# A change to a kernel

A Trainium2 kernel in raw Bass. Each change is traced through the code before it is run; then its result is given, and at the end why.

## The inputs

The reference program's inputs, by name, type and shape:

~~~text
x: float32 [128, 128, 128]
adj: float32 [128, 128, 128]
nodemask: float32 [128, 128]
L0_gnn_W1: float32 [5, 128, 256]
L0_gnn_b1: float32 [5, 256]
L0_gnn_W2: float32 [5, 256, 128]
L0_gnn_b2: float32 [5, 128]
L0_gnn_fusion_w: float32 [5]
L0_ffn_Wg: float32 [8, 128]
L0_ffn_bg: float32 [8]
L0_ffn_W1: float32 [8, 512, 128]
L0_ffn_b1: float32 [8, 512]
L0_ffn_W2: float32 [8, 128, 512]
L0_ffn_b2: float32 [8, 128]
L1_gnn_W: float32 [128, 128]
L1_gnn_b: float32 [128]
L1_ffn_sW1: float32 [128, 128]
L1_ffn_sb1: float32 [128]
L1_ffn_sW2: float32 [128, 128]
L1_ffn_sb2: float32 [128]
L1_ffn_sW3: float32 [128, 128]
L1_ffn_sb3: float32 [128]
L1_ffn_eW1: float32 [4, 128, 128]
L1_ffn_eb1: float32 [4, 128]
L1_ffn_eW2: float32 [4, 128, 64]
L1_ffn_eb2: float32 [4, 64]
L1_ffn_eW3: float32 [4, 64, 128]
L1_ffn_eb3: float32 [4, 128]
L1_ffn_gW: float32 [128, 4]
L1_ffn_gb: float32 [4]
~~~

## The kernel

This version passes the check below. Parts that the changes do not touch are left out, as marked.

~~~python
import numpy as np
import concourse.bass as bass
from concourse import mybir
from contextlib import ExitStack
F32 = mybir.dt.float32
F16 = mybir.dt.float16
F32R = mybir.dt.float32r
I32 = mybir.dt.int32
ALU = mybir.AluOpType
ACT = mybir.ActivationFunctionType
AX = mybir.AxisListType
P = 128
B = 128
N = P
D = P
R = 4
W = R * P
GROUPS = [list(range(25)), [0, 1, 2, 3, 4, 5, 6, 7, 8], [0, 9, 10, 11, 12, 13, 14], [6, 7, 8, 12, 13, 14],
          [3, 4, 5, 9, 10, 11]]
GN = [len(g) for g in GROUPS]
GPT = [P // n for n in GN]
GB = [-(-(-(-B // k)) // R) for k in GPT]
GOFF = [sum(GN[:g]) for g in range(len(GROUPS))]
GR = sum(GN)
NGB = sum(GB)
GHID = 256
E0 = 8
H0 = 512
HC = H0 // P
TILE = 512
NT = (2 * B * N + E0 * (TILE - 1)) // TILE
NTP = NT + NT % 2
NCOL = NTP * R
EW = HC * P + HC * D + HC + 2
E1 = 4
KV = 97
GWID = GHID + 2 * D + 2 + D
BIG = -3.0e38
def consts():
    i = np.arange(P)
    ident = np.eye(P, dtype=np.float32)
# ... lines 42 to 45 left out
    before = (i[:, None] < i[None, :]).astype(np.float32)
# ... lines 47 to 51 left out
        np.broadcast_to(np.arange(P, dtype=np.float32), (P, P)),
# ... lines 53 to 57 left out
        np.broadcast_to(np.arange(P, dtype=np.float32), (P, P)),
# ... lines 59 to 66 left out
CF_W = CF_J + NTP
CH_U, CH_1, CH_I, CH_H = 0, P, 2 * P, 3 * P
CH_W = 3 * P + NCOL
def build(nc, x_tok, x_grp, a_grp, w_grp, fus, wg, bg, w_exp, a_t, w_gcn, b_gcn, mask_t,
          w_s, b_s, e_w1, e_w2, e_w3, b_e, b_out, gw, gb, cf_d, ch_d, sel_d, selp_d, out):
    xln_d = nc.dram_tensor("xln_scratch", (B * N, D), F32, kind="Internal").ap()
    y_d = nc.dram_tensor("expert_rows_scratch", (NTP * TILE, D), F32, kind="Internal").ap()
    c_d = [nc.dram_tensor(f"group_rows_scratch{g}", (GB[g] * R * GPT[g] * GN[g], D), F32, kind="Internal").ap()
           for g in range(len(GROUPS))]
    top = ExitStack()
    with top:
        def alloc(ctx, name, shape, dt=F32):
            return ctx.enter_context(nc.sbuf_tensor(name, shape, dt))
        def bank(ctx, name, shape, dt=F32):
            return ctx.enter_context(nc.psum_tensor(name, shape, dt))
        def sem(name):
            return top.enter_context(nc.semaphore(name))
        def pair(name):
            return [sem(name + "_even"), sem(name + "_odd")]
        def turns(eng, n, body):
            body(0, 0, True, False)
            body(0, 1, True, True)
            with eng.Fori(2, n - 1, 2) as i:
                body(i, 0, True, True)
                body(i, 1, True, True)
            body(n, 0, False, True)
        def turns3(eng, n, body):
            body(0, 0, True, False, False)
            body(0, 1, True, True, False)
            with eng.Fori(2, n - 1, 2) as i:
                body(i, 0, True, True, True)
                body(i, 1, True, True, True)
            body(n, 0, False, True, True)
            body(n, 1, False, False, True)
# ... lines 101 to 104 left out
        ident = cf[:, CF_ID:CF_ID + P]
# ... lines 106 to 112 left out
        with ExitStack() as ctx:
# ... lines 114 to 171 left out
            with nc.Block() as block:
# ... lines 173 to 177 left out
                    def load(j):
                        sp.dma_start(xg[j % 2][:, :, :], x_grp[j]).then_inc(loaded[j % 2], 16)
                        sp.dma_start(ag[j % 2][:, :, :], a_grp[j]).then_inc(loaded[j % 2], 16)
                        sp.dma_start(wj[j % 2][:, :], w_grp[j]).then_inc(loaded[j % 2], 16)
# ... lines 182 to 204 left out
                @block.gpsimd
                def _(pool):
                    nc.gpsimd.memset(mhalf[:, :], -0.5).then_inc(half_set, 1)
                    pool.wait_ge(half_set, 1)
                    with pool.Fori(0, NGB - 1, 2) as i:
                        for p in range(2):
                            pool.wait_ge(pre_ready, i + p + 1)
                            nc.gpsimd.tensor_tensor(root[p][:, :], pre[p][:, :], mhalf[:, :], ALU.pow)\
                              .then_inc(root_done, 1)
# ... lines 214 to 238 left out
                def _(pe):
                    def body(i, p, front, back):
                        j = i + p
                        q = 1 - p
                        if front:
                            pe.wait_ge(a_ready, j + 1)
                            for k in range(R):
                                last = nc.tensor.matmul(p_deg[:, k:k + 1], ag[p][:, k, :], ones[:, :],
# ... lines 247 to 284 left out
                def _(dve):
# ... lines 286 to 302 left out
                    def body(i, p, front, back):
                        j = i + p
                        q = 1 - p
                        if front:
                            dve.wait_ge(loaded[p], 24 * i + 48)
                            nc.vector.tensor_tensor(ag[p][:, :, :], ag[p][:, :, :],
                                                    ident.unsqueeze(1).to_broadcast([P, R, P]), ALU.add)\
                              .then_inc(a_ready, 1)
                            for k in range(R):
                                last = nc.vector.bn_stats(st[p][:, k, :], xg[p][:, k, :])
# ... lines 313 to 366 left out
        with ExitStack() as ctx:
# ... lines 368 to 378 left out
            NB = B // R
# ... lines 380 to 391 left out
            with nc.Block() as block:
                @block.sync
                def _(sp):
                    sp.dma_start(sel[:, :], sel_d).then_inc(c_loaded, 16)
                    sp.dma_start(wgt[:, :], wg).then_inc(c_loaded, 16)
                    def load(j, p):
                        for g in range(len(GROUPS)):
                            src = c_d[g][0:B * GN[g], :].rearrange("(b n) d -> n b d", n=GN[g])
                            sp.dma_start(ct[p][GOFF[g]:GOFF[g] + GN[g], :, :], src[:, bass.ds(R * j, R), :])\
                              .then_inc(loaded[p], 16)
                    def store(j, p):
                        sp.wait_ge(xl_ready, j + 1)
                        sp.dma_start(xln_d.rearrange("(b n) d -> n b d", n=N)[:, bass.ds(R * j, R), :],
                                     xl[p][:, :, :]).then_inc(stored[p], 16)
# ... lines 406 to 414 left out
                    for p in range(2):
                        sp.wait_ge(stored[p], 8 * NB + 1)
                @block.gpsimd
                def _(pool):
                    with pool.Fori(0, NB - 1, 2) as i:
                        for p in range(2):
                            pool.wait_ge(pre_ready, i + p + 1)
                            nc.gpsimd.tensor_tensor(root[p][:, :], pre[p][:, :], mhalf[:, 0:R], ALU.pow)\
                              .then_inc(root_done, 1)
                @block.scalar
                def _(act):
                    def body(i, p, front, back):
                        j = i + p
                        if back:
                            act.wait_ge(t_done, j)
                            nc.scalar.activation(xt[1 - p][:, :], p_t[:, :, :].rearrange("p r d -> p (r d)"), ACT.Copy)\
                              .then_inc(xt_ready, 1)
                    turns(act, NB, body)
                @block.tensor
                def _(pe):
                    def body(i, p, front, back):
# ... lines 436 to 444 left out
                        if back:
                            pe.wait_ge(xl_ready, j)
                            for k in range(R):
                                last = nc.tensor.transpose(p_t[:, k, :], xl[q][:, k, :], ident)
                            last.then_inc(t_done, 1)
                            pe.wait_ge(xt_ready, j)
# ... lines 451 to 454 left out
                    pe.wait_ge(c_loaded, 32)
                    turns(pe, NB, body)
                @block.vector
                def _(dve):
                    dve.sem_inc(stored[0], 1)
                    dve.sem_inc(stored[1], 1)
                    def body(i, p, front, back):
# ... lines 462 to 475 left out
                        if front:
# ... lines 477 to 487 left out
                            nc.vector.tensor_scalar(pre[p][:, :], mv[p][:, :, 1], 1e-5, None, ALU.add)\
                              .then_inc(pre_ready, 1)
                    turns(dve, NB, body)
        with ExitStack() as ctx:
            lg = alloc(ctx, "lg", [P, B, E0])
# ... lines 493 to 539 left out
            with nc.Block() as block:
                @block.sync
                def _(sp):
                    sp.dma_start(bgs[:, :], bg).then_inc(c_loaded, 16)
                @block.gpsimd
                def _(pool):
                    nc.gpsimd.memset(zero[:, :], 0.0).then_inc(zero_set, 1)
                @block.scalar
                def _(act):
                    act.wait_ge(dif_ready, 1)
                    nc.scalar.activation(dif[:, :], dif[:, :], ACT.Exp).then_inc(exp_done, 1)
# ... lines 551 to 582 left out
                def _(dve):
                    count = [0]
                    def step(ins):
                        count[0] += 1
                        ins.then_inc(s, 1)
                        dve.wait_ge(s, count[0])
                    pri = cf[:, CF_PRI:CF_PRI + E0].unsqueeze(1).to_broadcast([P, B, E0])
                    flat = lambda t: t[:, :, :].rearrange("p b e -> p (b e)")
                    dve.wait_ge(c_loaded, 16)
                    h = B // 2
                    nc.vector.tensor_tensor(lg[:, 0:h, :], p_lg[:, 0:h * E0].rearrange("p (b e) -> p b e", e=E0),
                                            bgs[:, :].unsqueeze(1).to_broadcast([P, h, E0]), ALU.add)
                    step(nc.vector.tensor_tensor(lg[:, h:B, :],
                                                 p_lg[:, h * E0:B * E0].rearrange("p (b e) -> p b e", e=E0),
                                                 bgs[:, :].unsqueeze(1).to_broadcast([P, h, E0]), ALU.add))
                    src = lg
                    for k in range(2):
                        step(nc.vector.tensor_reduce(top_s[k][:, :], src[:, :, :], AX.X, ALU.max))
                        step(nc.vector.tensor_tensor(wide[:, :, :], src[:, :, :],
                                                     top_s[k][:, :].unsqueeze(2).to_broadcast([P, B, E0]),
                                                     ALU.is_equal))
                        step(nc.vector.tensor_tensor(wide[:, :, :], wide[:, :, :], pri, ALU.mult))
                        step(nc.vector.tensor_reduce(pm[:, :], wide[:, :, :], AX.X, ALU.max))
                        step(nc.vector.tensor_tensor(mask[k][:, :, :], wide[:, :, :],
                                                     pm[:, :].unsqueeze(2).to_broadcast([P, B, E0]), ALU.is_equal))
                        if k == 0:
                            step(nc.vector.scalar_tensor_tensor(flat(lg), flat(mask[0]), BIG, flat(lg),
# ... lines 610 to 615 left out
                    nc.vector.tensor_copy(tot[:, :], p_tot[:, 0:E0]).then_inc(tot_ready, 1)
                    nc.vector.tensor_tensor(tu[:, :, :], p_tot[:, 0:E0].unsqueeze(2).to_broadcast([P, E0, B]),
                                            ch[:, CH_U:CH_U + P].unsqueeze(1).to_broadcast([P, E0, B]), ALU.mult)\
                      .then_inc(tu_ready, 1)
                    dve.wait_ge(cnt_done, 1)
# ... lines 621 to 623 left out
                    step(nc.vector.tensor_copy(ntl[:, :], cnt_i[:, :]))
                    step(nc.vector.tensor_tensor(b8[:, :, :], ntl[:, :].unsqueeze(1).to_broadcast([P, E0, E0]),
                                                 cf[:, CF_B8:CF_B8 + E0 * E0].rearrange("p (a b) -> p a b", b=E0),
                                                 ALU.mult))
# ... lines 628 to 630 left out
                    step(nc.vector.tensor_tensor(tge[:, :, :],
                                                 cf[:, CF_J:CF_J + NTP].unsqueeze(2).to_broadcast([P, NTP, E0]),
                                                 end[:, :].unsqueeze(1).to_broadcast([P, NTP, E0]), ALU.is_ge))
                    step(nc.vector.tensor_reduce(tex[:, :], tge[:, :, :], AX.X, ALU.add))
                    step(nc.vector.tensor_scalar(texp[:, :], tex[:, :], float(E0 - 1), None, ALU.min))
                    for hb in range(2):
                        dve.wait_ge(rank_done, hb + 1)
                        e = slice(hb * E0 // 2, (hb + 1) * E0 // 2)
                        step(nc.vector.tensor_tensor(posf[:, e, :], p_rank[:, e, :],
                                                     base_r[:, e].unsqueeze(2).to_broadcast([P, E0 // 2, B]), ALU.add))
                    for k in range(2):
                        step(nc.vector.tensor_tensor(wide[:, :, :], mask[k][:, :, :],
# ... lines 643 to 656 left out
                    def one_hots(j, p):
                        for k in range(2):
                            m = 2 * p + k
                            nc.vector.tensor_scalar(lp[m][:, :], iota, lo_f[:, k, bass.ds(j, 1)],
                                                    cf[:, CF_P:CF_P + 1], ALU.is_equal, ALU.mult)
                            nc.vector.tensor_scalar(lt[m][:, :], iota, lo_f[:, k, bass.ds(j, 1)],
                                                    cf[:, bass.ds(j + CF_T, 1)], ALU.is_equal, ALU.mult)
                            last = nc.vector.tensor_scalar(hh[m][:, :], iota_h, hi_f[:, k, bass.ds(j, 1)], None,
                                                           ALU.is_equal)
                        last.then_inc(hot_ready, 1)
# ... lines 667 to 677 left out
        with ExitStack() as ctx:
# ... lines 679 to 686 left out
            p_x = bank(ctx, "p_ex", [P, R, D])
            p_h = [bank(ctx, f"p_eh{c}", [P, W]) for c in range(HC)]
            p_y = [bank(ctx, f"p_ey{p}", [P, W]) for p in range(2)]
            p_yo = bank(ctx, "p_eyo", [P, R, D])
# ... lines 691 to 694 left out
            wc_ready = sem("e_wc_ready")
            gathered = pair("e_gathered")
            idx_ready = sem("e_idx_ready")
            x_done = sem("e_x_done")
# ... lines 699 to 706 left out
            with nc.Block() as block:
                @block.sync
                def _(sp):
                    sp.dma_start(wall[:, :, :], w_exp).then_inc(w_loaded, 16)
                    dst = y_d.rearrange("(t p) d -> p t d", p=P)
                    with sp.Fori(0, NTP - 1, 2) as i:
                        for p in range(2):
                            sp.wait_ge(yo_ready, i + p + 1)
                            sp.dma_start(dst[:, bass.ds((i + p) * R, R), :], yo[p][:, :, :]).then_inc(stored[p], 16)
                    for p in range(2):
                        sp.wait_ge(stored[p], 8 * NTP + 1)
                @block.gpsimd
                def _(pool):
                    def gather(j, p):
                        nc.gpsimd.tensor_copy(idx[p][:, :], ids[:, bass.ds(j * R, R)]).then_inc(idx_ready, 1)
                        pool.wait_ge(idx_ready, j + 1)
                        pool.sem_inc(passed, 1)
                        for k in range(R):
                            pool.indirect_dma_start(
                                out=xg[p][:, k, :], out_offset=None, in_=xln_d,
                                in_offset=bass.IndirectOffsetOnAxis(ap=idx[p][:, k:k + 1], axis=0))\
                                .then_inc(gathered[p], 16)
                    gather(0, 0)
                    gather(1, 1)
                    with pool.Fori(2, NTP - 1, 2) as i:
                        for p in range(2):
                            pool.wait_ge(x_done, i + p - 1)
                            gather(i + p, p)
                @block.scalar
                def _(act):
                    def evacuate(j, p):
                        act.wait_ge(x_done, j + 1)
                        nc.scalar.activation(xt[p][:, :], p_x[:, :, :].rearrange("p r d -> p (r d)"), ACT.Copy)\
                          .then_inc(xt_ready, 1)
                    def hidden(j, p):
                        for c in range(HC):
                            act.wait_ge(h_done, HC * j + c + 1)
                            nc.scalar.activation(ht[p][:, c, :], p_h[c][:, :], ACT.Relu,
                                                 bias=wc[p][:, CB1 + c:CB1 + c + 1]).then_inc(ht_ready, 1)
                    evacuate(0, 0)
# ... lines 747 to 754 left out
                def _(pe):
                    def transpose_x(j, p, half):
                        pe.wait_ge(gathered[p], half * 16 * R + 16 * R)
                        for k in range(R):
                            last = nc.tensor.transpose(p_x[:, k, :], xg[p][:, k, :], ident)
                        last.then_inc(x_done, 1)
                    def up(j, p, c):
                        nc.tensor.matmul(p_h[c][:, :], w1(p, c), xt[p][:, :], start=True, stop=True).then_inc(h_done, 1)
                    def down(j, p, c):
                        pe.wait_ge(ht_ready, HC * j + c + 1)
                        last = nc.tensor.matmul(p_y[p][:, :], w2(p, c), ht[p][:, c, :], start=(c == 0),
                                                stop=(c == HC - 1))
                        if c == HC - 1:
                            last.then_inc(y_done, 1)
                    def transpose_y(j, p):
                        pe.wait_ge(yt_ready, j + 1)
                        for k in range(R):
                            last = nc.tensor.transpose(p_yo[:, k, :], yt[p][:, k * P:(k + 1) * P], ident)
                        last.then_inc(yo_done, 1)
                    def turn(i, p, after, before):
# ... lines 775 to 783 left out
                        if after:
                            if isinstance(i, int):
                                transpose_x(j + 1, 1 - p, (j + 1) // 2)
                            else:
                                pe.wait_ge(gathered[1 - p], (i + 2 * p) * (8 * R) + 16 * R)
                                for k in range(R):
                                    last = nc.tensor.transpose(p_x[:, k, :], xg[1 - p][:, k, :], ident)
                                last.then_inc(x_done, 1)
                        down(j, p, 2)
# ... lines 793 to 808 left out
                    def take(j, p):
                        e = dve.value_load(texp[0:1, bass.ds(j, 1)], min_val=0, max_val=E0 - 1)
                        nc.vector.tensor_copy(wc[p][:, :], wall[:, bass.ds(e, 1), :].rearrange("p a w -> p (a w)"))\
                          .then_inc(wc_ready, 1)
                    def rows(i, p):
                        j = i + p
                        dve.wait_ge(y_done, j + 1)
                        nc.vector.tensor_scalar(yt[p][:, :], p_y[p][:, :], wc[p][:, CB1 + HC:CB1 + HC + 1], None,
                                                ALU.add).then_inc(yt_ready, 1)
                    def turned(i, p):
                        j = i + p
                        dve.wait_ge(yo_done, j + 1)
                        dve.wait_ge(stored[p], 8 * i + 1)
                        nc.vector.tensor_copy(yo[p][:, :, :], p_yo[:, :, :]).then_inc(yo_ready, 1)
# ... lines 823 to 834 left out
        with ExitStack() as ctx:
            NB = B // R
            wgcn = alloc(ctx, "wgcn", [P, D])
            bgcn = alloc(ctx, "bgcn", [P, D])
            maskt = alloc(ctx, "maskt", [P, B])
            ws = alloc(ctx, "ws", [P, 3 * P])
            bs = alloc(ctx, "bs", [P, 2])
            w1 = alloc(ctx, "w1", [P, E1, P])
            w2 = alloc(ctx, "w2", [P, E1, P // 2])
            w3 = alloc(ctx, "w3", [P, 2, D])
            be = alloc(ctx, "be", [P, E1 + 2])
            vraw = alloc(ctx, "vraw", [KV, R, D])
            vout = alloc(ctx, "vout", [KV, R, D], F32R)
# ... lines 848 to 851 left out
            ones = alloc(ctx, "ones_l", [P, 1])
            at = [alloc(ctx, f"at{p}", [P, R, P]) for p in range(2)]
            yg = [alloc(ctx, f"yg{p}", [P, 2, R, D]) for p in range(2)]
            idx = [alloc(ctx, f"idx{p}", [P, 2, R], I32) for p in range(2)]
# ... lines 856 to 866 left out
            gr = alloc(ctx, "gr", [P, R, D])
            hs = [alloc(ctx, f"hs{k}", [P, W]) for k in range(2)]
            he = [alloc(ctx, f"he{e}", [P, W]) for e in range(E1)]
            rp = [alloc(ctx, f"rp{k}", [P, W]) for k in range(2)]
            rc = [alloc(ctx, f"rc{k}", [P, W]) for k in range(2)]
# ... lines 872 to 876 left out
            sv = [alloc(ctx, f"sv{k}", [P, R]) for k in range(8)]
            p_h = [bank(ctx, f"p_lh{k}", [P, W]) for k in range(2)]
            p_t = bank(ctx, "p_lt", [P, R, D])
            p_hl = bank(ctx, "p_hl", [P, R, D])
# ... lines 881 to 884 left out
            LG, CT = 16, P
# ... lines 886 to 889 left out
            cw_s = sem("l_cw_s")
            a_loaded = pair("l_a_loaded")
            gathered = pair("l_gathered")
            idx_ready = sem("l_idx_ready")
            a_ready = sem("l_a_ready")
            x2_ready = sem("l_x2_ready")
            deg_done = sem("l_deg_done")
# ... lines 897 to 902 left out
            weigh = sem("l_weigh_steps")
            sx = sem("l_router_steps")
            xn_ready = [sem(f"l_xn_ready{k}") for k in range(2)]
            t_done = sem("l_t_done")
            x3t_ready = sem("l_x3t_ready")
            x4t_ready = sem("l_x4t_ready")
            hl_done = sem("l_hl_done")
            gg_ready = sem("l_gg_ready")
            ag_done = sem("l_ag_done")
            gr_ready = sem("l_gr_ready")
            lg_done = sem("l_lg_done")
            d_ready = sem("l_d_ready")
            exp_done = sem("l_exp_done")
            cw_ready = sem("l_cw_ready")
            ct_done = sem("l_ct_done")
            cwt_ready = sem("l_cwt_ready")
            cb_done = sem("l_cb_done")
            h_done = sem("l_h_done")
            h_ready = sem("l_h_ready")
            rc_ready = sem("l_rc_ready")
            out_done = sem("l_out_done")
            out_ready = sem("l_out_ready")
            stored = pair("l_stored")
            NC = 13
            with nc.Block() as block:
                @block.sync
                def _(sp):
                    def load(j, p):
                        sp.dma_start(at[p][:, :, :], a_t[:, bass.ds(R * j, R), :]).then_inc(a_loaded[p], 16)
                    def store(j, p):
                        sp.wait_ge(out_ready, j + 2)
                        sp.dma_start(out.rearrange("b n d -> n b d")[:, bass.ds(R * j, R), :], outx[p][:, :, :])\
                          .then_inc(stored[p], 16)
                    load(0, 0)
                    load(1, 1)
                    for dst, src in ((wgcn[:, :], w_gcn), (bgcn[:, :], b_gcn), (maskt[:, :], mask_t),
                                     (ws[:, :], w_s), (bs[:, :], b_s), (w1[:, :, :], e_w1), (w2[:, :, :], e_w2),
                                     (w3[:, :, :], e_w3), (be[:, :], b_e), (vraw[:, :, :], b_out),
                                     (gws[:, :], gw), (gbs[:, :], gb), (selraw[:, :, :, :], selp_d)):
                        sp.dma_start(dst, src).then_inc(c_loaded, 16)
                    sp.wait_ge(ag_done, 1)
                    load(2, 0)
                    with sp.Fori(0, NB - 5, 2) as i:
                        for p in range(2):
                            sp.wait_ge(ag_done, i + p + 2)
                            load(i + p + 3, 1 - p)
                            store(i + p, p)
                    sp.wait_ge(ag_done, NB - 2)
                    load(NB - 1, 1)
                    for j in range(NB - 4, NB):
                        store(j, j % 2)
                    for p in range(2):
                        sp.wait_ge(stored[p], 8 * NB + 1)
                @block.gpsimd
                def _(pool):
                    def gather(j, p):
                        nc.gpsimd.tensor_copy(idx[p][:, :, :], pos_i[:, :, bass.ds(R * j, R)]).then_inc(idx_ready, 1)
                        pool.wait_ge(idx_ready, j + 1)
                        pool.sem_inc(passed, 1)
                        for c in range(2):
                            for k in range(R):
                                pool.indirect_dma_start(
                                    out=yg[p][:, c, k, :], out_offset=None, in_=y_d,
                                    in_offset=bass.IndirectOffsetOnAxis(ap=idx[p][:, c, k:k + 1], axis=0))\
                                    .then_inc(gathered[p], 16)
                    def roots(n, k):
                        pool.wait_ge(pre_ready[k], n)
                        w = (2 - k) * R
                        nc.gpsimd.tensor_tensor(root[k][:, 0:w], pre[k][:, 0:w], mhalf[:, 0:w], ALU.pow)\
                          .then_inc(root_done[k], 1)
                    gather(0, 0)
                    gather(1, 1)
                    roots(1, 0)
                    pool.wait_ge(x2_ready, 2)
                    gather(2, 0)
                    with pool.Fori(1, NB - 4, 2) as i:
                        for p in range(2):
                            j = i + p
                            roots(j, 1)
                            roots(j + 1, 0)
                            pool.wait_ge(x2_ready, 2 * j + 2)
                            gather(j + 2, 1 - p)
                    roots(NB - 3, 1)
                    roots(NB - 2, 0)
                    pool.wait_ge(x2_ready, 2 * (NB - 3) + 2)
                    gather(NB - 1, 1)
                    for j in (NB - 2, NB - 1):
                        roots(j, 1)
                        roots(j + 1, 0)
                    roots(NB, 1)
                @block.scalar
                def _(act):
                    act.sem_inc(stored[0], 1)
                    act.sem_inc(stored[1], 1)
                    act.wait_ge(c_loaded, 16 * NC)
                    act.wait_ge(set_, 2)
                    def relu(c, u, dst, bias):
                        act.wait_ge(h_done, 8 * c + u + 1)
                        nc.scalar.activation(dst, p_h[u % 2][:, :], ACT.Relu, bias=bias).then_inc(h_ready, 1)
                    def normalise(j, k, scale):
                        act.wait_ge(nb_ready[k], j + 1)
                        act.sem_inc(passed, 1)
                        for r in range(R):
                            last = nc.scalar.activation(
                                xn[k][:, r, :], xtok[:, bass.ds(R * j + r, 1), :].rearrange("p a d -> p (a d)"),
                                ACT.Identity, scale=scale[:, r:r + 1], bias=nb[k][:, r:r + 1])
                        last.then_inc(xn_ready[k], 1)
                    def body(i, p, first, middle, back):
                        j = i + p
                        if middle:
                            act.wait_ge(t_done, 2 * j - 1)
                            nc.scalar.activation(x3t[:, :], flat(p_t), ACT.Copy).then_inc(x3t_ready, 1)
                        if back:
                            relu(j - 2, 0, he[0][:, :], be[:, 0:1])
                            act.wait_ge(d_ready, 2 * j - 3)
                            nc.scalar.activation(sm[1][:, :, :], sm[1][:, :, :], ACT.Exp).then_inc(exp_done, 1)
                            relu(j - 2, 1, he[1][:, :], be[:, 1:2])
                            relu(j - 2, 2, he[2][:, :], be[:, 2:3])
                        if middle:
                            act.wait_ge(ag_done, j)
                            for k in range(R):
                                last = nc.scalar.activation(gr[:, k, :], p_ag[:, k, :], ACT.Relu, scale=dm[:, k:k + 1])
                            last.then_inc(gr_ready, 1)
                        if back:
                            act.wait_ge(d_ready, 2 * j - 2)
                            nc.scalar.activation(sv[4][:, :], sv[4][:, :], ACT.Exp).then_inc(exp_done, 1)
                            relu(j - 2, 3, he[3][:, :], be[:, 3:4])
                            relu(j - 2, 4, hs[0][:, :], bs[:, 0:1])
                            relu(j - 2, 5, rp[0][:, :], be[:, E1:E1 + 1])
                            relu(j - 2, 6, rp[1][:, :], be[:, E1 + 1:E1 + 2])
                            act.wait_ge(ct_done, j - 1)
                            nc.scalar.activation(cwt[0:3 * R * E1, :], p_sm[0:3 * R * E1, CT:CT + P], ACT.Copy)\
                              .then_inc(cwt_ready, 1)
                            relu(j - 2, 7, hs[1][:, :], bs[:, 1:2])
                        if middle:
                            normalise(j - 1, 1, root[1])
                            act.wait_ge(t_done, 2 * j)
                            nc.scalar.activation(x4t[:, :], flat(p_t), ACT.Copy).then_inc(x4t_ready, 1)
                        if first:
                            normalise(j, 0, rd)
                    turns3(act, NB, body)
                @block.tensor
                def _(pe):
                    def product(c, u, mms):
                        pe.wait_ge(h_ready, 8 * c + u + 1)
                        for dst, lhs, rhs in mms:
                            last = nc.tensor.matmul(dst, lhs, rhs, start=True, stop=True)
                        last.then_inc(h_done, 1)
                    def spread(dst, pair_):
                        for k in range(R):
                            last = nc.tensor.matmul(dst[:, k, :], selp[:, k, pair_, :], cwt[0:2 * R * E1, :],
                                                    start=True, stop=True)
                        last.then_inc(cb_done, 1)
                    def up(c, e):
                        product(c, e, [(p_h[e % 2][:, :], w1[:, e, :], x4t[:, :])])
                    def second(c, u, pair_):
                        a = 2 * pair_
                        product(c, u, [(p_h[u % 2][0:64, :], w2[:, a, :], he[a][:, :]),
                                       (p_h[u % 2][64:128, :], w2[:, a + 1, :], he[a + 1][:, :])])
                    def body(i, p, first, middle, back):
                        j = i + p
                        c = j - 2
                        q = 1 - p
                        if middle:
                            pe.wait_ge(xn_ready[0], j)
                            for k in range(R):
                                last = nc.tensor.transpose(p_t[:, k, :], xn[0][:, k, :], ident)
                            last.then_inc(t_done, 1)
                        if back:
                            up(c, 0)
                        if middle:
                            pe.wait_ge(x3t_ready, j)
                            for k in range(R):
                                last = nc.tensor.matmul(p_hl[:, k, :], x3t[:, k * P:(k + 1) * P], wgcn[:, :],
                                                        start=True, stop=True)
                            last.then_inc(hl_done, 1)
                        if first:
                            pe.wait_ge(a_ready, j + 1)
                            for k in range(R):
                                last = nc.tensor.matmul(p_sm[:, k:k + 1], at[p][:, k, :], ones[:, :],
                                                        start=True, stop=True)
                            last.then_inc(deg_done, 1)
                        if back:
                            up(c, 1)
                            up(c, 2)
                        if middle:
                            pe.wait_ge(gg_ready, j)
                            for k in range(R):
                                last = nc.tensor.matmul(p_ag[:, k, :], at[q][:, k, :], gg[:, k, :],
                                                        start=True, stop=True)
                            last.then_inc(ag_done, 1)
                        if back:
                            up(c, 3)
                            product(c, 4, [(p_h[0][:, :], ws[:, 0:P], x4t[:, :])])
                        if back:
                            second(c, 5, 0)
                            second(c, 6, 1)
                            pe.wait_ge(cw_ready, j - 1)
                            nc.tensor.transpose(p_sm[:, CT:CT + P],
                                                cws[:, :, :, :].rearrange("p c r e -> p (c r e)").bitcast(F32),
                                                ident).then_inc(ct_done, 1)
                            product(c, 7, [(p_h[1][:, :], ws[:, P:2 * P], hs[0][:, :])])
                            pe.wait_ge(cwt_ready, j - 1)
                            spread(p_cb, 0)
                            spread(p_hl, 1)
                            pe.wait_ge(out_ready, c + 1)
                            nc.tensor.matmul(flat(p_out), cwt[:, :], flat(vout), start=True, stop=False)
                            pe.wait_ge(h_ready, 8 * c + 10)
                            for k in range(R):
                                nc.tensor.matmul(p_out[:, k, :], hs[1][:, k * P:(k + 1) * P], ws[:, 2 * P:3 * P],
                                                 start=False, stop=False)
                        if middle:
                            pe.wait_ge(xn_ready[1], j)
                            for k in range(R):
                                last = nc.tensor.transpose(p_t[:, k, :], xn[1][:, k, :], ident)
                            last.then_inc(t_done, 1)
                        if back:
                            for u in range(2):
                                pe.wait_ge(rc_ready, 2 * c + u + 1)
                                for k in range(R):
# ... lines 1123 to 1132 left out
                    pe.wait_ge(c_loaded, 16 * NC)
                    turns3(pe, NB, body)
                @block.vector
                def _(dve):
                    dve.sem_inc(h_ready, 2)
                    dve.sem_inc(out_ready, 1)
                    nc.vector.memset(ones[:, :], 1.0).then_inc(set_, 1)
                    nc.vector.memset(outx[1][:, 0, :], 1.0)
                    nc.vector.memset(outx[0][:, 0, :], 0.0).then_inc(v_s, 1)
                    dve.wait_ge(v_s, 1)
                    nc.vector.tensor_copy(cwt[:, :], outx[1][0:KV, 0, :])
                    nc.vector.tensor_copy(cws[:, :, :, :].rearrange("p c r e -> p (c r e)"), outx[0][:, 0, :])\
                      .then_inc(set_, 1)
                    dve.wait_ge(c_loaded, 16 * NC)
                    nc.vector.tensor_copy(selp[:, :, :, :], selraw[:, :, :, :])
                    nc.vector.tensor_copy(vout[:, :, :], vraw[:, :, :]).then_inc(v_s, 1)
                    dve.wait_ge(v_s, 2)
                    for a, b in ((32, 64), (96, 97)):
                        hi = vout[a:b, :, :].bitcast(F32)
                        nc.vector.tensor_tensor(vout[a:b, :, :], vraw[a:b, :, :], hi, ALU.subtract)\
                          .then_inc(set_, 1)
                    SX = 17
                    pri = cf[:, CF_PRI + E0 - E1:CF_PRI + E0].unsqueeze(1).to_broadcast([P, R, E1])
                    over = lambda v: v[:, :].unsqueeze(2).to_broadcast([P, R, E1])
                    row = lambda j, r: xtok[:, bass.ds(R * j + r, 1), :].rearrange("p a d -> p (a d)")
                    def largest(src, v):
                        return nc.vector.tensor_reduce(v[:, :], src[:, :, :], AX.X, ALU.max)
                    def same(dst, src, v):
                        return nc.vector.tensor_tensor(dst[:, :, :], src[:, :, :], over(v), ALU.is_equal)
                    def times(dst, src, w):
                        return nc.vector.tensor_tensor(dst[:, :, :], src[:, :, :], w, ALU.mult)
                    def body(i, p, first, middle, back):
                        j = i + p
                        b = j - 1
                        def router(ins):
                            ins.then_inc(sx, 1)
                        def after(n):
                            dve.wait_ge(sx, SX * (j - 2) + n)
                        def choice(c, r):
                            ins = nc.vector.scalar_tensor_tensor(row(j, r), yg[p][:, c, r, :],
                                                                 prob[:, c, bass.ds(R * j + r, 1)], row(j, r),
                                                                 ALU.mult, ALU.add)
                            if r == R - 1:
                                ins.then_inc(x2_ready, 1)
                        def gcn_rows(r):
                            ins = nc.vector.scalar_tensor_tensor(gg[:, r, :], bgcn[:, :],
                                                                 root[0][:, R + r:R + r + 1], p_hl[:, r, :],
                                                                 ALU.mult, ALU.add)
                            if r == R - 1:
                                ins.then_inc(gg_ready, 1)
                        def stats(n, k, r):
                            ins = nc.vector.bn_stats(st[k][:, r, :], row(n, r))
                            if r == R - 1:
                                ins.then_inc(ln[k], 1)
                        if back:
                            dve.wait_ge(lg_done, j - 1)
                            router(nc.vector.tensor_tensor(sm[0][:, :, :],
                                                           p_sm[:, LG:LG + R * E1].rearrange("p (r e) -> p r e", e=E1),
                                                           gbs[:, :].unsqueeze(1).to_broadcast([P, R, E1]), ALU.add))
                        if first:
                            dve.wait_ge(a_loaded[p], 8 * i + 16)
                            nc.vector.tensor_tensor(at[p][:, :, :], at[p][:, :, :],
                                                    ident.unsqueeze(1).to_broadcast([P, R, P]), ALU.add)\
                              .then_inc(a_ready, 1)
                        if back:
                            after(1)
                            router(largest(sm[0], sv[0]))
                        if first:
                            dve.wait_ge(gathered[p], 64 * i + 128)
                            choice(0, 0)
                        if back:
                            after(2)
                            nc.vector.tensor_tensor(sm[1][:, :, :], sm[0][:, :, :], over(sv[0]), ALU.subtract)\
                              .then_inc(d_ready, 1)
                        if first:
                            choice(0, 1)
                            choice(0, 2)
                        if middle:
                            dve.wait_ge(hl_done, j)
                            gcn_rows(0)
                            gcn_rows(1)
                        if back:
                            dve.wait_ge(exp_done, 2 * j - 3)
                            router(nc.vector.tensor_reduce(sv[1][:, :], sm[1][:, :, :], AX.X, ALU.add))
                        if middle:
                            gcn_rows(2)
                        if back:
                            after(3)
                            router(nc.vector.reciprocal(sv[1][:, :], sv[1][:, :]))
                        if middle:
                            gcn_rows(3)
                        if back:
                            after(4)
                            router(times(sm[2], sm[1], over(sv[1])))
                        if first:
                            choice(0, 3)
                        if back:
                            after(5)
                            router(largest(sm[2], sv[2]))
                        if first:
                            dve.wait_ge(deg_done, j + 1)
                            nc.vector.tensor_scalar(pre[0][:, R:2 * R], p_sm[:, 0:R], 1e-8, None, ALU.add)
                            dve.wait_ge(x2_ready, 2 * j + 1)
                            choice(1, 0)
                        if back:
                            after(6)
                            router(same(sm[4], sm[2], sv[2]))
                        if first:
                            choice(1, 1)
                        if back:
                            after(7)
                            router(times(sm[4], sm[4], pri))
                        if first:
                            choice(1, 2)
                        if back:
                            after(8)
                            router(largest(sm[4], sv[7]))
                        if first:
                            choice(1, 3)
                        if back:
                            after(9)
# ... lines 1254 to 1366 left out
                        if back:
                            dve.wait_ge(out_done, j - 1)
                            dve.wait_ge(stored[p], 8 * i - 15)
                            nc.vector.tensor_tensor(outx[p][:, :, :], xtok[:, bass.ds(R * (j - 2), R), :],
                                                    p_out[:, :, :], ALU.add).then_inc(out_ready, 1)
                    turns3(dve, NB, body)
def layout(x, adj, nodemask, L0_gnn_W1, L0_gnn_b1, L0_gnn_W2, L0_gnn_b2, L0_gnn_fusion_w, L0_ffn_Wg, L0_ffn_bg,
           L0_ffn_W1, L0_ffn_b1, L0_ffn_W2, L0_ffn_b2, L1_gnn_W, L1_gnn_b, L1_ffn_sW1, L1_ffn_sb1, L1_ffn_sW2,
# ... lines 1375 to 1400 left out
        np.zeros((P, E0, 1), f)], axis=2)
# ... lines 1402 to 1419 left out
def kernel(**inputs):
    import concourse.bacc as bacc
    from concourse.bass_utils import run_bass_kernel_spmd
    nc = bacc.Bacc("TRN2", target_bir_lowering=False, num_devices=1)
    arrays, args = {}, []
    for name, a in layout(**{k: np.asarray(v) for k, v in inputs.items()}).items():
        arrays["in_" + name] = np.ascontiguousarray(a)
        args.append(nc.dram_tensor("in_" + name, a.shape, mybir.dt.from_np(a.dtype), kind="ExternalInput").ap())
    out = nc.dram_tensor("out_0", (B, N, D), F32, kind="ExternalOutput").ap()
    build(nc, *args, out)
    r = run_bass_kernel_spmd(nc, [arrays], core_ids=[0])
    return r.results[0]["out_0"]
~~~

## The check

Each version is built for the chip and then run in the instruction-level simulator with its race detector on. The run must end, and the outputs must be finite and agree with the reference within bounds. A version can fail by a data race, a semaphore race, a deadlock, NaN or inf, wrong values, a read of memory that it has not written, or a refusal by the build. The simulator fills memory that was never written with NaN and refuses most reads of bytes that still belong to an earlier tile. The race detector takes semaphore waits and drains, with what follows from them, as order. Queue order serves between TensorE's matmuls and transposes, except in the row-tile case below; on another engine it does not order a compute instruction's write after an earlier compute instruction's read, whatever the distance. It also counts as data races, when nothing orders them, two engines on one PSUM bank and 32-partition quadrant, reads included; two matmuls from different row tiles of one tiling mode into one bank and quadrant; and two Pool instructions in which different Q7 cores both read or both write the same 16 partitions, the cores being counted from each operand's start partition. A wait on an engine's compute instruction covers its earlier compute instructions. Most reads of SBUF or PSUM bytes last written under another tensor's name are refused, padding included.

## Change 1, to the kernel above

~~~diff
--- before.py
+++ after.py
@@ -965,27 +965,37 @@
                                     out=yg[p][:, c, k, :], out_offset=None, in_=y_d,
                                     in_offset=bass.IndirectOffsetOnAxis(ap=idx[p][:, c, k:k + 1], axis=0))\
                                     .then_inc(gathered[p], 16)
+                    def plus_one(j, p, n):
+                        pool.wait_ge(a_loaded[p], n)
+                        nc.gpsimd.tensor_tensor(at[p][:, :, :], at[p][:, :, :],
+                                                ident.unsqueeze(1).to_broadcast([P, R, P]), ALU.add)\
+                          .then_inc(a_ready, 1)
                     def roots(n, k):
                         pool.wait_ge(pre_ready[k], n)
                         w = (2 - k) * R
                         nc.gpsimd.tensor_tensor(root[k][:, 0:w], pre[k][:, 0:w], mhalf[:, 0:w], ALU.pow)\
                           .then_inc(root_done[k], 1)
                     gather(0, 0)
+                    plus_one(0, 0, 16)
                     gather(1, 1)
+                    plus_one(1, 1, 16)
                     roots(1, 0)
                     pool.wait_ge(x2_ready, 2)
                     gather(2, 0)
                     with pool.Fori(1, NB - 4, 2) as i:
                         for p in range(2):
                             j = i + p
+                            plus_one(j + 1, p, 8 * i + 24)
                             roots(j, 1)
                             roots(j + 1, 0)
                             pool.wait_ge(x2_ready, 2 * j + 2)
                             gather(j + 2, 1 - p)
+                    plus_one(NB - 2, 0, 8 * NB)
                     roots(NB - 3, 1)
                     roots(NB - 2, 0)
                     pool.wait_ge(x2_ready, 2 * (NB - 3) + 2)
                     gather(NB - 1, 1)
+                    plus_one(NB - 1, 1, 8 * NB)
                     for j in (NB - 2, NB - 1):
                         roots(j, 1)
                         roots(j + 1, 0)
@@ -1024,16 +1034,16 @@
                                 last = nc.scalar.activation(gr[:, k, :], p_ag[:, k, :], ACT.Relu, scale=dm[:, k:k + 1])
                             last.then_inc(gr_ready, 1)
                         if back:
+                            relu(j - 2, 3, he[3][:, :], be[:, 3:4])
                             act.wait_ge(d_ready, 2 * j - 2)
                             nc.scalar.activation(sv[4][:, :], sv[4][:, :], ACT.Exp).then_inc(exp_done, 1)
-                            relu(j - 2, 3, he[3][:, :], be[:, 3:4])
                             relu(j - 2, 4, hs[0][:, :], bs[:, 0:1])
                             relu(j - 2, 5, rp[0][:, :], be[:, E1:E1 + 1])
                             relu(j - 2, 6, rp[1][:, :], be[:, E1 + 1:E1 + 2])
+                            relu(j - 2, 7, hs[1][:, :], bs[:, 1:2])
                             act.wait_ge(ct_done, j - 1)
                             nc.scalar.activation(cwt[0:3 * R * E1, :], p_sm[0:3 * R * E1, CT:CT + P], ACT.Copy)\
                               .then_inc(cwt_ready, 1)
-                            relu(j - 2, 7, hs[1][:, :], bs[:, 1:2])
                         if middle:
                             normalise(j - 1, 1, root[1])
                             act.wait_ge(t_done, 2 * j)
@@ -1097,11 +1107,11 @@
                         if back:
                             second(c, 5, 0)
                             second(c, 6, 1)
+                            product(c, 7, [(p_h[1][:, :], ws[:, P:2 * P], hs[0][:, :])])
                             pe.wait_ge(cw_ready, j - 1)
                             nc.tensor.transpose(p_sm[:, CT:CT + P],
                                                 cws[:, :, :, :].rearrange("p c r e -> p (c r e)").bitcast(F32),
                                                 ident).then_inc(ct_done, 1)
-                            product(c, 7, [(p_h[1][:, :], ws[:, P:2 * P], hs[0][:, :])])
                             pe.wait_ge(cwt_ready, j - 1)
                             spread(p_cb, 0)
                             spread(p_hl, 1)
@@ -1190,22 +1200,18 @@
                                                            p_sm[:, LG:LG + R * E1].rearrange("p (r e) -> p r e", e=E1),
                                                            gbs[:, :].unsqueeze(1).to_broadcast([P, R, E1]), ALU.add))
                         if first:
-                            dve.wait_ge(a_loaded[p], 8 * i + 16)
-                            nc.vector.tensor_tensor(at[p][:, :, :], at[p][:, :, :],
-                                                    ident.unsqueeze(1).to_broadcast([P, R, P]), ALU.add)\
-                              .then_inc(a_ready, 1)
+                            dve.wait_ge(gathered[p], 64 * i + 128)
+                            choice(0, 0)
                         if back:
                             after(1)
                             router(largest(sm[0], sv[0]))
                         if first:
-                            dve.wait_ge(gathered[p], 64 * i + 128)
-                            choice(0, 0)
+                            choice(0, 1)
                         if back:
                             after(2)
                             nc.vector.tensor_tensor(sm[1][:, :, :], sm[0][:, :, :], over(sv[0]), ALU.subtract)\
                               .then_inc(d_ready, 1)
                         if first:
-                            choice(0, 1)
                             choice(0, 2)
                         if middle:
                             dve.wait_ge(hl_done, j)
~~~

### Trace

1. The hunks, in the diff's order.
- Pool: new `plus_one(j, p, n)` waits on `a_loaded[p]`, does `at[p] += ident` in place and increments `a_ready`. It is called for tiles 0 and 1, tile j+1 in the loop, and tiles NB-2 and NB-1.
- ACT: `relu(.,3)` moves ahead of the `d_ready` wait and second Exp. `relu(.,7)` (reads `p_h[1]`, writes `hs[1]`) moves ahead of the `ct_done` wait and the `cwt` copy.
- PE: `product(c, 7)` (writes `p_h[1]`, reads `hs[0]`) moves ahead of the `cw_ready` wait and the `p_sm` transpose.
- DVE: the add into `at[p]` leaves with its wait on `a_loaded[p]` and its `a_ready` increment. `choice(0,0)` and `choice(0,1)` move one slot earlier.

2. Counts of `plus_one`, with NB = 32. SP loads tile t into `at[t%2]`, so tile t needs `a_loaded[t%2] >= 16*(t//2+1)`.
- Tiles 0 and 1 need 16, as written.
- `Fori(1, 28, 2)` gives i = 1..27. At i=1, p=0 the tile is 2 in slot 0, with wait 32. At p=1 the tile is 3 in slot 1, with wait 32.
- At i=13 the tiles are 14 and 15, with wait 128 = 16·8. At i=27 they are 28 and 29, with wait 240 = 16·15.
- The tail has tile 30 in slot 0 and tile 31 in slot 1, with wait 256 = 16·16.
- `a_ready` rises 32 times in tile order, from Pool alone, so PE's `a_ready >= j+1` still names tile j.

3. Can different loads meet one `a_loaded[p]` wait? The load of tile t+2 waits on `ag_done >= t+1`. That is the aggregation of tile t at PE turn t+1, after PE waited for `a_ready >= t+1`. Pool has therefore passed the wait for t and finished its write. One DMA is in flight per slot, and the overwrite of `at` is ordered behind Pool's write and PE's reads.

4. Operands and neighbours on Pool. `at[p]` and `ident` are fp32 in SBUF, start at partition 0 and span 128 partitions, so each Q7 core touches its own 16. No PSUM is involved. `at[p]` is first written by the DMA under that name. `ident` is a slice of `cf`, whose load is left out; it belongs to a block ahead of this one, and earlier phases already read it. The neighbours `gather` and `roots` use `idx`, `pos_i`, `yg`, `y_d`, `pre`, `root` and `mhalf`, with no shared bytes. Successive `plus_one` calls alternate slots, and the same slot is chained through step 3.

5. Does Pool's new wait close a cycle? `plus_one(j+1)` needs load j+1, which needs `ag_done >= j`, given in PE turn j.
- That needs `gg_ready >= j` from DVE turn j's `gcn_rows`, which reads `root[0]` from `roots(j,0)`. Pool issued that in the previous half-trip.
- Ahead of `gcn_rows`, DVE turn j waits for `gathered` of tile j, issued two half-trips earlier. `roots(j,1)` now sits behind `plus_one(j+1)`.
- ACT consumes `root[1]` in `normalise(j-1, 1)` late in turn j. PE waits `xn_ready[1] >= j` late in turn j, after the `p_ag` matmuls. `ag_done` j therefore does not depend on `roots(j,1)`.
- SP order per half-trip is: wait `ag_done >= j'+2`, load j'+3, `store(j')` waiting `out_ready >= j'+2`. Load j+1 thus stands behind `store(j-3)`, which needs `out_ready >= j-1`. That is the preset 1 plus tile j-3's output at the end of DVE turn j-1. It needs `out_done` from PE turn j-1, behind `xn_ready[1] >= j-1` and so `roots(j-1,1)`, already issued.
- Prologue: `plus_one(1,1,16)` needs only an unconditional load.
- Tail: `plus_one(30)` needs `ag_done >= 29`, hence `roots(29,0)` and `gather(29)`, both from i=27, p=1. `plus_one(31)` needs `ag_done >= 30`, hence `roots(30,0)` and `gather(30)`, both earlier in the stream.
- The printed waits form no cycle. DVE's waits on `root_done` are left out.

6. Waits that left DVE. Only `a_loaded[p]` goes, and the printed DVE code touches `at` nowhere else. Did DVE's `a_ready` increment order anything more? PE's degree matmul of turn j writes `p_sm[:, 0:4]` after `a_ready >= j+1`. That increment came after DVE's read of `p_sm[:, LG:LG+16]` (the `sm[0]` add, opening turn j), so it covered that read and all earlier DVE work. It now comes from Pool.

7. What else orders the degree matmul after that read? Both use the tensor `p_sm`, at columns 0..3 and 16..31 with a transpose at 128..255, all within 1 KiB per partition and on all 128 partitions. The Trainium skill, page "PSUM — Partial Sum Buffer", states that two engines collide on one bank and quadrant even at disjoint columns. Take j=2, the first turn with `back`. PE's printed waits ahead of the degree matmul are these.
- `xn_ready[0] >= 2` comes from ACT's `normalise(1, 0)` at the end of ACT turn 1, behind `nb_ready[0]` from DVE turn 1.
- `h_ready >= 1` is the preset.
- `x3t_ready >= 2` comes from ACT's first copy of turn 2, behind `t_done >= 3` from PE.
- `a_ready >= 3` comes from `plus_one(2)`. Pool's earlier waits, apart from those on its own `idx_ready` and on the loads of tiles 0 and 1, are `x2_ready >= 2` (DVE turn 0), `pre_ready[0] >= 1`, and `a_loaded[0] >= 32`, which leads through SP to `ag_done >= 1` and `gg_ready >= 1` in DVE turn 1.
None reaches DVE turn 2. In a middle turn j=14, `plus_one(14)` follows `ag_done >= 13` and `out_ready >= 12`, which are turn 13 or older.

8. The opposite order. DVE's read waits `lg_done >= j-1`. The lines incrementing it are left out. A count of j-1 for tile j-2 is not incremented in any printed line ahead of the degree matmul of turn j, so it comes from the end of turn j-1 or from the end of turn j. The end of turn j is impossible, since `cw_ready >= j-1` in turn j depends on the router. The read of bank `p_sm` and the PE write to it are left unordered from j=2.

9. The read `p_sm[:, 0:R]` of turn j-1 against the next degree write. `nb_ready[0]` and `normalise` with `rd` appear to chain it to `xn_ready[0] >= j`, through lines left out; this is not judged.

10. The ACT and PE reorder. The `relu` order stays 0..7, so the `h_done` and `h_ready` counts hold. `product(c,7)` waits `h_ready >= 8c+8`, meaning `relu(5)` is done, which covers `hs[0]` and the read of `p_h[1]` by `relu(3)`. `p_h[1]` was also written by u=5, and `relu(5)` has read it. `relu(7)` needs `h_done >= 8c+8`, now given before `cw_ready`, so no cycle arises. `relu(3)` needs `up(c,3)`, independent of the `d_ready >= 2j-2` that it moved ahead of. The rewrite of `hs[1]` follows `h_done` of a later PE instruction than its readers.

11. DVE's moved `choice` calls stay behind the `gathered[p]` wait and write distinct rows, with `after(n)` counts unchanged.

12. Weighing. Counts, legality and liveness hold. The removed `a_ready` increment on DVE was the only printed edge between DVE's router read of `p_sm` and PE's degree matmul into the same bank. The forecast is a PSUM bank race at turn 2, with the reservation that `p_sm`'s allocation is not printed.

Verdict before the run: it fails with a data race (chance of passing: 10 in 100).

### Result

The version failed with a data race.

~~~text
PsumBankConflict: PSUM bank conflict (core 0): PE WRITE(p_sm) and the earlier DVE READ(p_sm) both use PSUM bank 5, partitions 0-31, and nothing orders them: the earlier instruction is DVE instruction #1954 and engine PE is only synchronized with DVE instructions through #1953.
Prior Instruction I-2996 : DVE TensorTensor wait:S[l_lg_done]>=R[DVE_tmp_2993] out=[dt.float32@sm0_set:[[16, 128], [1, 16]]] in=[dt.float32@p_sm_set+16:[[512, 128], [1, 16]], dt.float32@gbs_set:[[4, 128], [0, 4], [1, 4]]] op=AluOpType.add  update:S[l_router_steps]++1
Current Instruction I-2577 :  PE Matmult wait:S[l_a_ready]>=R[PE_tmp_2574] out=[dt.float32@p_sm_set:[[512, 128], [1, 1]]] in=[dt.float32@ones_l_set:[[1, 128], [1, 1]], dt.float32@at0_set:[[512, 128], [1, 128]]] start_tensor_calc=True stop_tensor_calc=True tile_size=(128, 128) tile_position=(0, 0) 
~~~

## Trying a fix

Steps 6 to 8 found it: I-2996 is DVE's router read of `p_sm` at offset 16 under `l_lg_done`, and I-2577 is PE's degree matmul under `l_a_ready`. Order reaches #1953, one short of #1954. A wait by PE on the read's own router increment would supply the order.

~~~diff
--- before.py
+++ after.py
@@ -1088,4 +1088,6 @@
                             last.then_inc(hl_done, 1)
                         if first:
+                            if back:
+                                pe.wait_ge(sx, 17 * c + 1)
                             pe.wait_ge(a_ready, j + 1)
                             for k in range(R):
~~~

Router step 1 of turn j raises `sx` to 17*(j-2)+1, so PE now waits for exactly that read and all earlier DVE work. The step needs only `lg_done` of the preceding PE turn, so no cycle arises. Later increments follow the counted ones on DVE. The remaining risk is another dependence on the removed DVE wait in left-out lines; the old coverage on PE is otherwise restored except for the moved add. Chance of passing: 86 in 100.

The patched version passed the check.

The pass confirms that the wait on `sx` supplies the missing order and brings no deadlock in the simulator; the patched version was not run on a chip. It cures the fault and keeps the add on Pool. It gives up the chance for PE's degree matmul to run ahead of DVE's router read. "needs only `lg_done`" is false: DVE's queue puts `out_done` and `stored` waits of turn j-1 ahead, all met by earlier work. "the old coverage on PE is otherwise restored" fails for turns 0 and 1, which have no `back`. In turn 0 the old `a_ready` also ordered PE's read of `ones` after DVE's memset; what orders it now stands in lines left out. The printed code shows no other place to mend.

## Why change 1 failed

A wait on a compute instruction's increment also covers that engine's earlier compute instructions. In the kernel before the change, DVE's add into `at[p]` stood behind the router read and raised `a_ready`, so PE's existing wait covered both.

A chip would be exposed too (not run): the Trainium skill, page "PSUM — Partial Sum Buffer", states that a TensorE write overlapping a VectorE read in one bank and quadrant raises an error and can corrupt the read, even at disjoint columns.

The trace in hindsight. Steps 6 and 7 decided it, and both hold: the lost `a_ready` increment on DVE, and no remaining PE wait reaching DVE's turn j.

Step 5 is false in one detail, "both from i=27, p=1": `gather(j + 2, 1 - p)` issues `gather(29)` at j = 27, which is i=27, p=0, and only `roots(29,0)` comes from p=1. Both still stand ahead of `plus_one(30)` in Pool's stream, so the step's conclusion is unchanged.

Step 8 rested on the left-out `lg_done` increment, step 9 on left-out `nb_ready` lines, step 4 on the left-out `cf` load. The message settles step 12's doubt: `p_sm` rows are 512 fp32, one whole bank. The patched version's simulator pass shows no deadlock from step 5's waits.

To carry over. When an instruction that carries a semaphore increment moves to another engine, list every earlier instruction on the old engine that a wait on that increment also covered. Check PSUM accesses among them by bank and quadrant, not by column.
